# Transformer layer: softmax-feature linear attention and block-quantised gated feed-forward network

A Trainium2 kernel in raw Bass, and a series of changes to it. Each change is traced through the code, then its result is given.

Each engine has its own instruction stream in an `nc.Block`, and `run` unrolls token tiles of 128 rows, four to a step `i`, through `attention` and, 17 steps later, `ffn`. Attention projects with split high and low operands, takes a softmax of queries and keys per head, accumulates a key-value product in `pkv`, masks it into `kv_m` and folds it with `wo` into `pc`. The feed-forward part quantises activations in blocks of 16, applies a gated product and a down projection, and adds the result to `res`. Two layer norms run in row batches: the vector engine computes `rstd` and `nbias` by Newton steps, and the scalar engine's `normalise` applies them. Explicit semaphores, raised as the instructions that carry an increment finish, order the reuse of buffers and PSUM banks.

## The inputs

The reference program's inputs, by name, type and shape:

~~~text
L0_attn_hidden_states: float32 [16, 512, 256]
L0_attn_Wq: float32 [256, 256]
L0_attn_bq: float32 [256]
L0_attn_Wk: float32 [256, 256]
L0_attn_bk: float32 [256]
L0_attn_Wv: float32 [256, 256]
L0_attn_bv: float32 [256]
L0_attn_Wo: float32 [256, 256]
L0_attn_bo: float32 [256]
L0_ffn_w_gate: float32 [704, 256]
L0_ffn_w_up: float32 [704, 256]
L0_ffn_w_down: float32 [256, 704]
~~~

## The kernel

This version passes the check below. Parts that the changes do not touch are left out, as marked.

~~~python
from contextlib import ExitStack
import concourse.bass as bass
from concourse import mybir
F32 = mybir.dt.float32
F32R = mybir.dt.float32r
BF16 = mybir.dt.bfloat16
U8 = mybir.dt.uint8
U32 = mybir.dt.uint32
I32 = mybir.dt.int32
ALU = mybir.AluOpType
ACT = mybir.ActivationFunctionType
AX_X = mybir.AxisListType.X
P = 128
T = 4
HD = 16
BLK = 16
FEPS = 1e-6
LN_EPS = 1e-5
TINY = 1e-12
SHY = 1.0 + 2.0 ** -22
NEWTON = 3
BOWL = (4.0 / 3.0) ** 0.5
STEP = 8.0
FLOOR = 84.0
LN_OPS = 4 + 3 * NEWTON
LN_SLOTS = {1: (4,), 2: (1, 5), 3: (0, 3, 6), 4: (0, 2, 4, 6), 7: (0, 1, 2, 3, 4, 5, 6)}
LN_A = ((0, 24, 1, 32), (24, 40, 2, 72))
LN_B = ((0, 32, 2, 38), (32, 16, 2, 54), (48, 8, 4, 62), (56, 4, 7, 66), (60, 4, 7, 70))
def need(eng, sem, count):
    if not (isinstance(count, int) and count <= 0):
        eng.wait_ge(sem, count)
def layer_kernel(nc, x_tok, x_feat, Wq, bq, Wk, bk, Wv, bv, Wo, bo, w_ffn, I, out):
    D, TOK = x_feat.shape
    NT = TOK // P
    NS = NT // T
    KC = D // P
    HB = P // HD
    NH = D // HD
    NW = w_ffn.shape[0]
    IC = NW // 3
    IP = IC * P
    DC = IC // KC
    HALF = I // 2
    NB = I // BLK
    XB = D // BLK
    with ExitStack() as ctx:
        def sb(name, shape, dt=F32):
            return ctx.enter_context(nc.sbuf_tensor(name, shape, dt))
        def sem(name):
            return ctx.enter_context(nc.semaphore(name))
        res = sb("res", [P, NT * D])
        row_sum, row_sq = (sb(f"row_{k}", [P, 2 * NT]) for k in ("sum", "sq"))
        dump = sb("dump", [P, D])
        rstd = sb("rstd", [P, NT])
        nbias = sb("nbias", [P, NT])
        ln_v = sb("ln_v", [P, 10 * T])
        ln_h = sb("ln_h", [P, 10 * T], U32)
        ln_t = sb("ln_t", [P, 10 * T])
        ln_u = sb("ln_u", [P, 10 * T])
        ident = sb("ident", [P, P])
        mask = sb("mask", [P, KC, P])
        qkv_hi = sb("qkv_hi", [P, KC, 3 * D], F32R)
        qkv_lo = sb("qkv_lo", [P, KC, 3 * D], F32R)
        bias_b = sb("bias_b", [P, 2 * D])
        bias_r = sb("bias_r", [P, D], F32R)
        ones_r = sb("ones_r", [P, P], F32R)
        wo = sb("wo", [P, KC, D])
        bo_b = sb("bo_b", [P, D])
        wf_hi = sb("wf_hi", [P, KC, NW * P], F32R)
        wf_lo = sb("wf_lo", [P, KC, NW * P], F32R)
        SCRATCH = 15616
# ... lines 72 to 85 left out
        def cube(a, b):
            return part(a * b).rearrange("p (a b) -> p a b", a=a)
# ... lines 88 to 139 left out
        bank = [ctx.enter_context(nc.psum_tensor(f"bank{k}", [P, 512], F32)) for k in range(6)]
        wide = ctx.enter_context(nc.psum_tensor("wide", [P, 1024], F32))
# ... lines 142 to 158 left out
        e_max, e_s2s, e_invs, e_xns, e_ys, e_mgs, e_cs, e_gs, x_q = (
            sem(f"e_{k}") for k in "max s2 inv xn y mg c g q".split())
        x_t, x_hi, x_lo = sem("x_t"), sem("x_hi"), sem("x_lo")
        gu_a, gu_b, si_a, si_b, h_a, h_b, h_max, h_s2, h_inv, h_xn, h_y, h_mg, h_c, h_g, h_q = (
            sem(f"b_{k}") for k in
            "gua gub sia sib ha hb hmax hs2 hinv hxn hy hmg hc hg hq".split())
        h_t, h_hi, h_lo, d_s, y_s, y_sq, y_ln, y_o = (
            sem(f"b_{k}") for k in "ht hhi hlo d y ysq yln yo".split())
        block = ctx.enter_context(nc.Block())
        A_FROM, A_LOOP, A_TO = -1, (4, NS - 1), NS + 14
        B_FROM, B_TO = -2, NS + 3
        JOIN = NS + 1
        def ready(m, batches):
            starts = [start + -(-LN_OPS // pace) for _, _, pace, start in batches]
            spans = [later - start for start, later in zip(starts, starts[1:])] + [batches[-1][1]]
            return [(g, first + k) for g, (first, count, _, _) in enumerate(batches) for k in range(count)
                    if starts[g] + k * spans[g] // count == m]
        def ln_ops(k, m, batches):
            for g, (_, _, pace, start) in enumerate(batches):
                slots = LN_SLOTS[pace]
                if k in slots:
                    at = slots.index(k) + pace * (m - start)
                    if 0 <= at < LN_OPS:
                        yield at, g
        def live(i, t, ahead=0):
            return not isinstance(i, int) or 0 <= T * i + t + ahead < NT
        def live_seq(i, ahead=0, count=NS):
            return not isinstance(i, int) or 0 <= i + ahead < count
        def pair(i, t, ahead):
            return 2 * i + (t + ahead) // 2, (t + ahead) // 2 % 2
        def run(eng, attention, ffn):
            for i in range(A_FROM, JOIN + B_TO):
                for t in range(T):
                    if i < A_TO:
                        attention(i, [t])
                    if i - JOIN >= B_FROM:
                        ffn(i - JOIN, [t])
        def w_bank(i):
            return pkv if isinstance(i, int) and i > NS else pc
        def rows(m):
            return bass.ds(m * D, D)
        def heads(ap):
            return ap.rearrange("p (h d) -> p h d", d=HD)
        def blocks(ap):
            return ap.rearrange("p (b e) -> p b e", e=BLK)
        def over(ap, n, e=BLK):
            return ap.unsqueeze(2).broadcast_to((P, n, e))
        @block.sync
        def _(sp):
            def weights(k, w):
                sp.dma_start(w_qkv[:, :, k * D:(k + 1) * D],
                             w.rearrange("(c p) n -> p c n", p=P)).then_inc(ld_qkv[k], 16)
            def bias(k, b):
                sp.dma_start(bias_b[:, k * D:(k + 1) * D],
                             b.rearrange("(a n) -> a n", a=1).broadcast_to((P, D))).then_inc(ld_bias[0], 16)
# ... lines 214 to 253 left out
            for t in range(T):
                sp.wait_ge(st_out[t], 16 * NS)
        @block.gpsimd
        def _(pool):
            pool.memset(ident[:, :], 0.0).then_inc(consts, 1)
            pool.memset(mask[:, :, :], 1.0 / (1.0 + FEPS)).then_inc(consts, 1)
            pool.wait_ge(consts, 1)
            pool.affine_select(out=ident[:, :], in_=ident[:, :], compare_op=ALU.not_equal, fill=1.0,
                               base=0, pattern=[[-1, P]], channel_multiplier=1).then_inc(consts, 1)
            band = mask[:, :, :].rearrange("p c (h d) -> p c h d", d=HD)
            pool.wait_ge(consts, 2)
            pool.affine_select(out=band, in_=band, compare_op=ALU.is_ge, fill=0.0, base=0,
                               pattern=[[0, KC], [-HD, HB], [0, HD]], channel_multiplier=1).then_inc(consts, 1)
            pool.wait_ge(consts, 4)
            pool.affine_select(out=band, in_=band, compare_op=ALU.is_ge, fill=0.0, base=HD - 1,
                               pattern=[[0, KC], [HD, HB], [0, HD]], channel_multiplier=-1).then_inc(consts, 1)
            for b in range(2):
                pool.memset(prob[b][:, 0:NH, HD:], FEPS * FEPS / (1.0 + FEPS))
                pool.memset(prob[b][:, NH:, HD:], FEPS)
            pool.memset(bias_r[:, :].bitcast(F32), 0.0)
            pool.memset(ones_r[:, :].bitcast(F32), 0.0).then_inc(consts, 1)
            pool.wait_ge(consts, 6)
            pool.memset(ones_r[0:1, :].bitcast(F32), 1.0)
            pool.memset(ones_r[32:33, :].bitcast(F32), 1.0).then_inc(consts, 1)
            pool.wait_ge(consts, 7)
            pool.memset(hq[0][:, I:IP], 0.0)
            pool.memset(hq[1][:, I:IP], 0.0).then_inc(consts, 1)
            def attention(i, steps=range(T)):
                for t in steps:
                    m = T * i + t
                    if live(i, t, -2):
                        b = t % 2
                        need(pool, a_rec, m - 1)
                        need(pool, a_post, m - 3)
                        pool.tensor_tensor(heads(feat[b]), prob[b][:, :, 0:HD], over(hrec[b], 2 * NH, HD),
                                           ALU.mult).then_inc(a_feat, 1)
                    if live(i, t, 2):
                        s = (t + 2) % T
                        need(pool, a_xhi, m + 3)
                        need(pool, a_qkv, m + 2 - T + 1)
                        pool.tensor_tensor(xt_lo[s], xt_raw[s], xt_hi[s].bitcast(F32),
                                           ALU.subtract).then_inc(a_xlo, 1)
                    if live(i, t, -6):
                        s = (t - 6) % T
                        if isinstance(i, int) and i < A_LOOP[0]:
                            pool.wait_ge(ld_wo, 32)
                        need(pool, ld_x[s], 16 * (i - 1 if t >= 2 else i - 2) + 16)
                        need(pool, a_res, m - 6 - T + 1)
                        pool.tensor_tensor(x_bo[s], x_in[s], bo_b[:, :], ALU.add).then_inc(a_xbo, 1)
                    if t == 2 and live_seq(i, 0, NW):
                        need(pool, w_mgs, i + 1)
                        need(pool, w_gs, i)
                        pool.tensor_tensor(w_c, w_xn, w_mg, ALU.add).then_inc(w_cs, 1)
                    if t == 0 and live_seq(i, 0, NW):
                        need(pool, w_invs, i + 1)
                        need(pool, w_cs, i)
                        need(pool, w_ys, i)
                        pool.tensor_tensor(blocks(w_xn), blocks(w_raw), over(w_inv, XB), ALU.mult).then_inc(w_xns, 1)
                    if t == 3 and live_seq(i, 0, NW):
                        need(pool, w_t, i)
                        need(pool, w_scs, i + 1)
                        need(pool, w_gs, i + 1)
                        pool.tensor_tensor(blocks(w_q), blocks(w_g), over(w_sc, XB), ALU.mult).then_inc(w_qs, 1)
            def ffn(i, steps=range(T)):
                for t in steps:
                    m = T * i + t
                    b, b1 = t % 2, (t + 1) % 2
                    if isinstance(i, int) and (i, t) == (0, 0):
                        pool.wait_ge(a_feat, NT)
                        pool.wait_ge(a_post, NT)
                        pool.wait_ge(a_c, NS)
                    if live(i, t, -2):
                        need(pool, h_xn, m - 1)
                        need(pool, h_g, m - 3)
                        need(pool, h_mg, m - 1)
                        pool.tensor_tensor(hc[b], hxn[b], hmg[b], ALU.add).then_inc(h_c, 1)
                    if live(i, t, 2):
                        s = (t + 2) % T
                        p, e = pair(i, t, 2)
                        half = slice(t % 2 * D, (t % 2 + 1) * D)
                        scales = slice(t % 2 * XB, (t % 2 + 1) * XB)
                        need(pool, e_gs, p + 1)
                        need(pool, x_t, m + 2 - T + 1)
                        pool.tensor_tensor(blocks(xq[:, s * D:(s + 1) * D]), blocks(e_g[e][:, half]),
                                           over(e_s2[p % 3][:, scales], XB), ALU.mult).then_inc(x_q, 1)
                    if live(i, t, -1):
                        need(pool, h_q, m - 2)
                        need(pool, h_c, m - 2)
                        need(pool, h_y, m - 2)
                        need(pool, h_inv, m)
                        pool.tensor_tensor(blocks(hxn[b1]), blocks(hid[b1]), over(binv[b1], NB),
                                           ALU.mult).then_inc(h_xn, 1)
                    if live(i, t, -2):
                        need(pool, h_t, m - 3)
                        need(pool, h_g, m - 1)
                        pool.tensor_tensor(hq[b][:, 0:I].rearrange("p (a c e) -> p a c e", a=11, e=BLK),
                                           hg[b].rearrange("p (a c e) -> p a c e", a=11, e=BLK),
                                           bs2[b].unsqueeze(3).broadcast_to((P, 11, NB // 11, BLK)),
                                           ALU.mult).then_inc(h_q, 1)
                    if t % 2 == 0 and live(i, t, 6):
                        p, e = pair(i, t, 6)
                        need(pool, e_max, p + 1)
                        need(pool, e_invs, p - 2)
                        need(pool, x_q, 2 * (p - 2))
                        pool.tensor_scalar(e_s2[p % 3], e_mx[e], SHY / 6.0, TINY * SHY, ALU.mult, ALU.max).then_inc(e_s2s, 1)
                    if t % 2 and live(i, t, 5):
                        p, e = pair(i, t, 5)
                        need(pool, e_invs, p + 1)
                        need(pool, e_cs, p - 1)
                        need(pool, e_ys, p - 1)
                        pool.tensor_tensor(blocks(e_xn[e]), blocks(res[:, bass.ds(p * 2 * D, 2 * D)]),
                                           over(e_inv[e], 2 * XB), ALU.mult).then_inc(e_xns, 1)
            run(pool, attention, ffn)
        @block.scalar
        def _(act):
# ... lines 369 to 377 left out
            def seed(n):
                act.activation(pqk[n % 2][:, :], bias_b[:, 0:2 * D], ACT.Copy).then_inc(a_seed, 1)
# ... lines 380 to 389 left out
            def squares(n, norm, added, sq):
                at = bass.ds(n + norm * NT, 1)
                if norm == 1 and n == 0:
                    act.wait_ge(a_sq, NT)
                need(act, sq, n)
                need(act, added, n + 1)
                act.activation(dump[:, :], res[:, rows(n)], ACT.Square, bias=row_sum[:, at], scale=-1.0 * D,
                               accum_out=row_sq[:, at]).then_inc(sq, 1)
            def normalise(n, dst, ln, count, done):
                need(act, ln, count)
                act.activation(dst, res[:, rows(n)], ACT.Identity, bias=nbias[:, bass.ds(n, 1)],
                               scale=rstd[:, bass.ds(n, 1)]).then_inc(done, 1)
            def attention(i, steps=range(T)):
                for t in steps:
                    m = T * i + t
                    b1 = (t - 1) % 2
                    def q_hi():
                        s = (t - 3) % T
                        need(act, a_post, m - 2)
                        need(act, a_out, m - 3 - T + 1)
                        act.activation(qt_hi[s], pqt[b1][:, 0:KC * P].rearrange("p (c n) -> p c n", c=KC),
                                       ACT.Copy).then_inc(a_qhi, 1)
                    if live(i, t, -1):
                        need(act, a_qkv, m)
                        need(act, a_post, m - 2)
                        act.activation(v_sb[b1], pv[:, 0:D], ACT.Copy).then_inc(a_v, 1)
                    if t == 1 and live_seq(i, 0, NW):
                        need(act, w_mgs, i)
                        need(act, w_xns, i + 1)
                        act.activation(w_y, w_xn, ACT.Square, scale=BOWL).then_inc(w_ys, 1)
                        need(act, w_cs, i)
                        need(act, w_gs, i)
                        need(act, w_ys, i + 1)
                        act.activation(w_mg, w_y, ACT.Copy, bias=FLOOR, scale=STEP).then_inc(w_mgs, 1)
                    if t == 1 and live_seq(i, 0, NW) and live_seq(i, 1, NW):
                        need(act, w_max, i + 1)
                        need(act, w_xns, i + 1)
                        act.dma_start(w_raw, w_ffn.rearrange("j p n -> (j p) n")[bass.ds((i + 1) * P, P), :]
                                      ).then_inc(ld_w, 16)
                    if t < 3 and live(i, t, -3):
                        q_hi()
                    if live(i, t, -1):
                        need(act, a_sub, m)
                        act.activation(prob[b1][:, :, 0:HD], prob[b1][:, :, 0:HD], ACT.Exp).then_inc(a_exp, 1)
                    if m >= 1 and live(i, t, 1):
                        need(act, a_sub, m)
                        seed(m + 1)
                    if t == 3 and live(i, t, -3):
                        q_hi()
                    if m + 2 >= 2 and live(i, t, 2):
                        x_hi_step(m + 2)
                    if t == 2 and live_seq(i, -1):
                        need(act, a_c, i)
                        need(act, a_out, T * (i - 1))
                        act.activation(c_hi[:, :, :], pc.rearrange("p (c n) -> p c n", c=KC),
                                       ACT.Copy).then_inc(a_chi, 1)
                    if t == 0 and live_seq(i, -1, NW):
                        need(act, w_t, i)
                        act.activation(wf_hi[:, :, bass.ds((i - 1) * P, P)],
                                       w_bank(i)[:, 0:D].rearrange("p (c n) -> p c n", c=KC), ACT.Copy).then_inc(w_his, 1)
                    if live(i, t, -8):
                        squares(m - 8, 0, a_res, a_sq)
                    for g, n in ready(m, LN_A):
                        normalise(n, res[:, rows(n)], a_ln, LN_OPS * (g + 1), a_x1)
            def ffn(i, steps=range(T)):
                for t in steps:
                    m = T * i + t
                    b, b1 = t % 2, (t + 1) % 2
                    if isinstance(i, int) and (i, t) == (-1, 3):
                        act.wait_ge(a_qkv, NT)
                        act.wait_ge(a_xlo, NT)
                    if isinstance(i, int) and (i, t) == (0, 0):
                        act.wait_ge(a_feat, NT)
                        act.wait_ge(a_post, NT)
                        act.wait_ge(a_c, NS)
                    if isinstance(i, int) and (i, t) == (0, 3):
                        act.wait_ge(a_out, NT)
                        act.wait_ge(a_qlo, NT)
                    if live(i, t, -1):
                        need(act, gu_b, m)
                        need(act, h_b, m - 1)
                        act.activation(gated[1], pg[1][:, 0:HALF], ACT.Silu).then_inc(si_b, 1)
                    if t % 2 == 0 and live(i, t, 4):
                        p, e = pair(i, t, 4)
                        need(act, e_xns, p + 1)
                        need(act, e_mgs, p - 1)
                        act.activation(e_y[e], e_xn[e], ACT.Square, scale=BOWL).then_inc(e_ys, 1)
                    if live(i, t, -6):
                        squares(m - 6, 1, y_s, y_sq)
                    for g, n in ready(m, LN_B):
                        need(act, st_out[n % T], 16 * (n // T))
                        normalise(n, o_t[n % T], y_ln, LN_OPS * (g + 1), y_o)
                    if live(i, t):
                        need(act, gu_a, m + 1)
                        need(act, h_a, m)
                        act.activation(gated[0], pg[0][:, 0:HALF], ACT.Silu).then_inc(si_a, 1)
                    if live(i, t, -3):
                        need(act, h_t, m - 2)
                        need(act, d_s, m - 4)
                        act.activation(hqt_hi[b1][:, :, :], wide[:, 0:IP].rearrange("p (c n) -> p c n", c=IC),
                                       ACT.Copy).then_inc(h_hi, 1)
                    if live(i, t, 1):
                        need(act, x_t, m + 2)
                        need(act, gu_b, m)
                        act.activation(xqt_hi[b1][:, :, :], pxt[:, 0:KC * P].rearrange("p (c n) -> p c n", c=KC),
                                       ACT.Copy).then_inc(x_hi, 1)
                    if t % 2 == 0 and live(i, t, 4):
                        p, e = pair(i, t, 4)
                        need(act, e_ys, p + 1)
                        need(act, e_cs, p - 1)
                        need(act, e_gs, p - 1)
                        act.activation(e_mg[e], e_y[e], ACT.Copy, bias=FLOOR, scale=STEP).then_inc(e_mgs, 1)
                    if live(i, t, -1):
                        need(act, h_xn, m)
                        need(act, h_mg, m - 2)
                        act.activation(hy[b1], hxn[b1], ACT.Square, scale=BOWL).then_inc(h_y, 1)
                    if live(i, t, -1):
                        need(act, h_y, m)
                        need(act, h_c, m - 2)
                        need(act, h_g, m - 2)
                        act.activation(hmg[b1], hy[b1], ACT.Copy, bias=FLOOR, scale=STEP).then_inc(h_mg, 1)
            run(act, attention, ffn)
        @block.vector
        def _(dve):
# ... lines 514 to 517 left out
                                  ALU.subtract).then_inc(wq_lo_s, 1)
            dve.wait_ge(consts, 6)
            dve.wait_ge(ld_bias[1], 16)
            dve.tensor_copy(bias_r[0:1, :], bias_f[0:1, :]).then_inc(bias_s, 1)
            dve.tensor_copy(bias_r[32:33, :], bias_f[32:33, :]).then_inc(bias_s, 1)
            dve.wait_ge(bias_s, 2)
            dve.tensor_tensor(bias_r[32:33, :], bias_f[32:33, :], bias_r[32:33, :].bitcast(F32),
                              ALU.subtract).then_inc(bias_s, 1)
            def layer_norm(k, g, batches, norm, done, sq):
                n, count = batches[g][0:2]
                at = slice(n, n + count)
                stat = slice(n + norm * NT, n + count + norm * NT)
                v, h, t_, u = (x[:, 0:count] for x in (ln_v, ln_h, ln_t, ln_u))
                y = rstd[:, at]
                if k == 0:
                    if norm == 1:
                        dve.wait_ge(a_x1, n + count)
                    dve.wait_ge(sq, n + count)
                    op = dve.tensor_scalar(v, row_sq[:, stat], 1.0 / D ** 3, LN_EPS, ALU.mult, ALU.add)
                else:
                    dve.wait_ge(done, g * LN_OPS + k)
                    if k == 1:
                        op = dve.tensor_scalar(h, v.bitcast(U32), 1, None, ALU.logical_shift_right)
                    elif k == 2:
                        op = dve.tensor_scalar(y.bitcast(I32), h, -1.0, float(0x5F3759DF), ALU.mult, ALU.add)
                    elif k == LN_OPS - 1:
                        op = dve.scalar_tensor_tensor(nbias[:, at], row_sum[:, stat], -1.0 / D, y, ALU.mult, ALU.mult)
                    elif k % 3 == 0:
                        op = dve.scalar_tensor_tensor(t_, y, -0.5, y, ALU.mult, ALU.mult)
                    elif k % 3 == 1:
                        op = dve.tensor_tensor(u, t_, v, ALU.mult)
                    else:
                        op = dve.scalar_tensor_tensor(y, u, 1.5, y, ALU.add, ALU.mult)
                op.then_inc(done, 1)
            def attention(i, steps=range(T)):
                for t in steps:
                    m = T * i + t
                    b, b1 = t % 2, (t - 1) % 2
                    def ln(k):
                        for at, g in ln_ops(k, m, LN_A):
                            layer_norm(at, g, LN_A, 0, a_ln, a_sq)
                    def q_lo():
                        s = (t - 3) % T
                        need(dve, a_qhi, m - 2)
                        need(dve, a_out, m - 3 - T + 1)
                        dve.tensor_tensor(qt_lo[s], pqt[b1][:, 0:KC * P].rearrange("p (c n) -> p c n", c=KC),
                                          qt_hi[s].bitcast(F32), ALU.subtract).then_inc(a_qlo, 1)
                    def residual():
                        need(dve, a_xbo, m - 6)
# ... lines 567 to 574 left out
                    if t == 3 and live_seq(i, 1, NW):
# ... lines 576 to 578 left out
                        dve.tensor_reduce(w_mx, blocks(w_raw), axis=AX_X, op=ALU.max,
                                          apply_absolute_value=True).then_inc(w_max, 1)
                    if t == 3 and live_seq(i, 0, NW):
                        need(dve, w_cs, i + 1)
                        need(dve, w_qs, i)
                        dve.tensor_tensor(w_g, w_c, w_mg, ALU.subtract).then_inc(w_gs, 1)
                    if live(i, t):
                        need(dve, a_qk, m + 1)
                        need(dve, a_sub, m - 1)
                        dve.tensor_reduce(hmax[b], heads(pqk[b][:, :]), axis=AX_X, op=ALU.max).then_inc(a_max, 1)
                    ln(1)
                    if t == 3 and live_seq(i, 1, NW):
                        need(dve, w_max, i + 2)
                        need(dve, w_invs, i + 1)
                        dve.tensor_scalar(w_s2, w_mx, SHY / 6.0, TINY * SHY, ALU.mult, ALU.max).then_inc(w_s2s, 1)
                    if t == 0 and live_seq(i, 0, NW):
                        need(dve, w_max, i + 1)
                        need(dve, w_qs, i)
                        dve.tensor_scalar(w_sc, w_mx, 1.0 / (6.0 * SHY), TINY / SHY, ALU.mult, ALU.max).then_inc(w_scs, 1)
                    if live(i, t, -1):
                        if (i, t) == (0, 1):
                            dve.wait_ge(consts, 6)
                        need(dve, a_exp, m)
                        need(dve, a_rec, m - 2)
                        dve.tensor_reduce(hsum[b1], prob[b1], axis=AX_X, op=ALU.add).then_inc(a_sum, 1)
                    if t == 3 and live(i, t, -7):
                        residual()
# ... lines 606 to 613 left out
                                          ALU.subtract).then_inc(a_sub, 1)
                    ln(4)
                    if live(i, t, -1):
                        need(dve, a_sum, m)
                        need(dve, a_feat, m - 2)
                        dve.reciprocal(hrec[b1], hsum[b1]).then_inc(a_rec, 1)
                    if t == 1 and live_seq(i, -1):
                        need(dve, a_post, T * i)
                        need(dve, a_c, i - 1)
                        dve.tensor_tensor(kv_m, pkv[:, 0:KC * P].rearrange("p (c n) -> p c n", c=KC),
                                          mask[:, :, :], ALU.mult).then_inc(a_kvm, 1)
                    ln(5)
                    if t == 3 and live_seq(i, 1, NW):
                        need(dve, w_s2s, i + 2)
                        need(dve, w_xns, i + 1)
                        dve.reciprocal(w_inv, w_s2).then_inc(w_invs, 1)
                    if t == 0 and live_seq(i, -1, NW):
                        need(dve, w_his, i)
                        dve.tensor_tensor(wf_lo[:, :, bass.ds((i - 1) * P, P)],
                                          w_bank(i)[:, 0:D].rearrange("p (c n) -> p c n", c=KC),
# ... lines 634 to 641 left out
            def ffn(i, steps=range(T)):
                for t in steps:
# ... lines 644 to 648 left out
                    if isinstance(i, int) and (i, t) == (0, 0):
                        dve.wait_ge(a_feat, NT)
                        dve.wait_ge(a_post, NT)
                        dve.wait_ge(a_c, NS)
                    if isinstance(i, int) and (i, t) == (0, 3):
                        dve.wait_ge(a_out, NT)
                    if isinstance(i, int) and (i, t) == (0, 2):
                        dve.wait_ge(a_res, NT)
                    even, odd = t % 2 == 0, t % 2 == 1
                    def ln(k):
                        for at, g in ln_ops(k, m, LN_B):
                            layer_norm(at, g, LN_B, 1, y_ln, y_sq)
                    if even and live(i, t, 6):
                        p, e = pair(i, t, 6)
                        if isinstance(i, int):
                            dve.wait_ge(a_x1, 2 * p + 2)
                        need(dve, e_s2s, p - 1)
                        dve.tensor_reduce(e_mx[e], blocks(res[:, bass.ds(p * 2 * D, 2 * D)]), axis=AX_X,
                                          op=ALU.max, apply_absolute_value=True).then_inc(e_max, 1)
                    if live(i, t, -1):
                        need(dve, si_b, m)
                        need(dve, h_xn, m - 2)
                        dve.tensor_tensor(hid[b1][:, HALF:I], gated[1], pu[1][:, 0:HALF], ALU.mult).then_inc(h_b, 1)
                    ln(0)
                    if live(i, t, -5):
                        need(dve, d_s, m - 4)
                        dve.scalar_tensor_tensor(res[:, rows(m - 5)], pd[:, 0:D], 1.0, res[:, rows(m - 5)], ALU.mult, ALU.add,
                                                 accum_out=row_sum[:, NT + m - 5:NT + m - 4]).then_inc(y_s, 1)
                    if live(i, t, -1):
                        need(dve, h_b, m)
                        need(dve, h_s2, m - 2)
                        dve.tensor_reduce(bmx[b1][:, NB // 2:NB], blocks(hid[b1][:, HALF:I]), axis=AX_X, op=ALU.max,
                                          apply_absolute_value=True).then_inc(h_max, 1)
                    ln(1)
                    if odd and live(i, t, 5):
                        p, e = pair(i, t, 5)
# ... lines 685 to 687 left out
                    if odd and live(i, t, 3):
                        p, e = pair(i, t, 3)
                        need(dve, e_mgs, p + 1)
                        need(dve, e_gs, p - 1)
                        dve.tensor_tensor(e_c[e], e_xn[e], e_mg[e], ALU.add).then_inc(e_cs, 1)
                    if live(i, t, -1):
                        need(dve, h_max, 2 * m)
                        need(dve, h_inv, m - 2)
                        need(dve, h_q, m - 2)
                        dve.tensor_scalar(bs2[b1], bmx[b1], SHY / 6.0, TINY * SHY, ALU.mult, ALU.max).then_inc(h_s2, 1)
                    ln(2)
                    if live(i, t, -1):
                        need(dve, h_s2, m)
                        need(dve, h_xn, m - 2)
                        dve.reciprocal(binv[b1], bs2[b1]).then_inc(h_inv, 1)
                    if live(i, t, -2):
                        need(dve, h_c, m - 1)
                        need(dve, h_q, m - 3)
                        dve.tensor_tensor(hg[b], hc[b], hmg[b], ALU.subtract).then_inc(h_g, 1)
                    ln(3)
                    if live(i, t):
                        need(dve, si_a, m + 1)
                        need(dve, h_xn, m - 1)
                        dve.tensor_tensor(hid[b][:, 0:HALF], gated[0], pu[0][:, 0:HALF], ALU.mult).then_inc(h_a, 1)
                    ln(4)
                    if live(i, t, -3):
                        need(dve, h_hi, m - 2)
                        need(dve, d_s, m - 4)
                        dve.tensor_tensor(hqt_lo[b1][:, :, :], wide[:, 0:IP].rearrange("p (c n) -> p c n", c=IC),
                                          hqt_hi[b1][:, :, :].bitcast(F32), ALU.subtract).then_inc(h_lo, 1)
                    if live(i, t):
                        need(dve, h_a, m + 1)
                        need(dve, h_s2, m - 1)
                        dve.tensor_reduce(bmx[b][:, 0:NB // 2], blocks(hid[b][:, 0:HALF]), axis=AX_X, op=ALU.max,
                                          apply_absolute_value=True).then_inc(h_max, 1)
                    ln(5)
                    if live(i, t, 1):
                        need(dve, x_hi, m + 2)
                        need(dve, gu_b, m)
                        dve.tensor_tensor(xqt_lo[b1][:, :, :], pxt[:, 0:KC * P].rearrange("p (c n) -> p c n", c=KC),
                                          xqt_hi[b1][:, :, :].bitcast(F32), ALU.subtract).then_inc(x_lo, 1)
                    ln(6)
                    if odd and live(i, t, 3):
# ... lines 731 to 736 left out
        def _(pe):
            def three(dst, x_hi_ap, x_lo_ap, w_hi_ap, w_lo_ap, chunks, first=True):
                terms = [(x, w, c) for c in range(chunks)
                         for x, w in ((x_hi_ap, w_hi_ap), (x_hi_ap, w_lo_ap), (x_lo_ap, w_hi_ap))]
# ... lines 741 to 745 left out
            for b in range(2):
                for c in range(2):
                    last = pe.matmul(pqk[b][:, c * D:(c + 1) * D], ident[:, :], mask[:, :, :],
                                     start=c == 0, stop=True, skip_group_check=True)
                last.then_inc(opened, 1)
            pe.wait_ge(wq_lo_s, 2)
            def qkv(dst, t, lo, hi):
                return three(dst, lambda c: xt_hi[t][:, c, :], lambda c: xt_lo[t][:, c, :],
                             lambda c: qkv_hi[:, c, lo:hi], lambda c: qkv_lo[:, c, lo:hi], KC, first=False)
            def attention(i, steps=range(T)):
                for t in steps:
                    m = T * i + t
                    b = t % 2
                    def out_step():
                        s = (t - 7) % T
                        need(pe, a_qlo, m - 6)
                        need(pe, a_clo, i - 1 if t < 3 else i)
                        need(pe, a_res, m - 7)
                        three(po[:, 0:D], lambda c: qt_hi[s][:, c, :], lambda c: qt_lo[s][:, c, :],
                              lambda c: c_hi[:, c, :], lambda c: c_lo[:, c, :], KC).then_inc(a_out, 1)
                    if t < 3 and live(i, t, -7):
                        out_step()
                    if live(i, t):
                        need(pe, a_xlo, m + 1)
                        need(pe, a_seed, m + 1)
                        qkv(pqk[b][:, :], t, 0, 2 * D).then_inc(a_qk, 1)
                    if t == 3 and live(i, t, -7):
                        out_step()
                    if t == 0 and live_seq(i, -1, NW):
                        need(pe, w_qs, i)
                        need(pe, a_clo, min(i - 2, NS) if isinstance(i, int) else i - 2)
                        for c in range(KC):
                            last = pe.transpose(w_bank(i)[:, c * P:(c + 1) * P], w_q[:, c * P:(c + 1) * P], ident[:, :])
                        last.then_inc(w_t, 1)
                    if live(i, t):
                        if isinstance(i, int) and (i, t) == (0, 0):
                            pe.wait_ge(wq_lo_s, 3)
                            pe.wait_ge(consts, 7)
                            pe.wait_ge(bias_s, 3)
                        need(pe, a_v, m)
                        pe.matmul(pv[:, 0:D], ones_r[:, :], bias_r[:, :], start=True, stop=False,
                                  skip_group_check=True)
                        qkv(pv[:, 0:D], t, 2 * D, 3 * D).then_inc(a_qkv, 1)
                    if t == 2 and live_seq(i, -1):
                        if isinstance(i, int) and i < A_LOOP[0]:
                            pe.wait_ge(ld_wo, 32)
                        need(pe, a_kvm, i)
                        need(pe, w_los, min(i, NW) if isinstance(i, int) else i)
                        for c in range(KC):
                            last = pe.matmul(pc[:, c * D:(c + 1) * D], kv_m[:, c, :], wo[:, c, :],
                                             start=True, stop=True)
                        last.then_inc(a_c, 1)
                    if live(i, t, -2):
                        s = (t - 2) % T
                        need(pe, a_feat, m - 1)
                        need(pe, a_v, m - 1)
                        need(pe, a_qlo, m - 3)
                        if s == 0:
                            need(pe, a_kvm, i)
                        for c in range(KC):
                            pe.transpose(pqt[b][:, c * P:(c + 1) * P], feat[b][:, c * P:(c + 1) * P], ident[:, :])
                        for c in range(KC):
                            last = pe.matmul(pkv[:, c * P:(c + 1) * P], v_sb[b][:, c * P:(c + 1) * P],
                                             feat[b][:, D + c * P:D + (c + 1) * P],
                                             start=s == 0 and c == 0, stop=s == T - 1, skip_group_check=True)
                        last.then_inc(a_post, 1)
            def gate_up(h, b):
                for dst, at in ((pg[h], 0), (pu[h], IP)):
                    cols = slice(at + h * HALF, at + (h + 1) * HALF)
                    last = three(dst[:, 0:HALF], lambda c: xqt_hi[b][:, c, :], lambda c: xqt_lo[b][:, c, :],
                                 lambda c: wf_hi[:, c, cols], lambda c: wf_lo[:, c, cols], KC)
                return last
            def down(w):
                return lambda k: w[:, k // DC, 2 * IP + (k % DC) * D:2 * IP + (k % DC + 1) * D]
            def ffn(i, steps=range(T)):
                for t in steps:
                    m = T * i + t
                    b, b1 = t % 2, (t + 1) % 2
                    if isinstance(i, int) and (i, t) == (-1, 3):
                        pe.wait_ge(a_qlo, NT)
                    if isinstance(i, int) and (i, t) == (0, 0):
                        pe.wait_ge(a_sub, NT)
                        pe.wait_ge(a_v, NT)
                        pe.wait_ge(w_los, 2 * IC)
                    if isinstance(i, int) and (i, t) == (0, 3):
                        pe.wait_ge(a_res, NT)
                        pe.wait_ge(a_clo, NS)
                        pe.wait_ge(w_los, NS)
                        pe.wait_ge(consts, 8)
                    if isinstance(i, int) and (i, t) == (1, 0):
                        pe.wait_ge(w_los, NW)
                    if live(i, t):
                        need(pe, x_lo, m + 1)
                        need(pe, h_a, m)
                        gate_up(0, b).then_inc(gu_a, 1)
                    if live(i, t, -3):
                        need(pe, h_q, m - 2)
                        need(pe, h_lo, m - 3)
                        for c in range(IC):
                            last = pe.transpose(wide[:, c * P:(c + 1) * P], hq[b1][:, c * P:(c + 1) * P], ident[:, :])
                        last.then_inc(h_t, 1)
                    if live(i, t, 1):
                        s = (t + 1) % T
                        need(pe, x_q, m + 2)
                        need(pe, x_lo, m + 1)
                        for c in range(KC):
                            last = pe.transpose(pxt[:, c * P:(c + 1) * P],
                                                xq[:, s * D + c * P:s * D + (c + 1) * P], ident[:, :])
                        last.then_inc(x_t, 1)
                    if live(i, t, -4):
                        need(pe, h_lo, m - 3)
                        need(pe, y_s, m - 4)
                        three(pd[:, 0:D], lambda c: hqt_hi[b][:, c, :], lambda c: hqt_lo[b][:, c, :],
                              down(wf_hi), down(wf_lo), IC).then_inc(d_s, 1)
                    if live(i, t):
                        need(pe, h_b, m)
                        gate_up(1, b).then_inc(gu_b, 1)
            run(pe, attention, ffn)
_ATTN = [f"L0_attn_{n}" for n in ("Wq", "bq", "Wk", "bk", "Wv", "bv", "Wo", "bo")]
# ... lines 865 to 872 left out
def kernel(**inputs):
# ... lines 874 to 884 left out
    args = [nc.dram_tensor(n, a.shape, mybir.dt.from_np(a.dtype), kind="ExternalInput").ap()
            for n, a in arrays.items()]
    out = nc.dram_tensor("out", tokens.shape, F32, kind="ExternalOutput").ap()
# ... lines 888 to 891 left out
~~~

## The check

Each version is built for the chip and then run in the instruction-level simulator with its race detector on. The run must end, and the outputs must be finite and agree with the reference within bounds. A version can fail by a data race (a PSUM bank conflict among them), a semaphore race, a deadlock, NaN or inf, wrong values, a read of memory that it has not written, or a refusal by the build. The simulator fills memory that was never written with NaN and refuses most reads of bytes that still belong to an earlier tile.

## Change 1, to the kernel above

~~~diff
--- before.py
+++ after.py
@@ -23,9 +23,9 @@
 STEP = 8.0
 FLOOR = 84.0
 LN_OPS = 4 + 3 * NEWTON
-LN_SLOTS = {1: (4,), 2: (1, 5), 3: (0, 3, 6), 4: (0, 2, 4, 6), 7: (0, 1, 2, 3, 4, 5, 6)}
-LN_A = ((0, 24, 1, 32), (24, 40, 2, 72))
-LN_B = ((0, 32, 2, 38), (32, 16, 2, 54), (48, 8, 4, 62), (56, 4, 7, 66), (60, 4, 7, 70))
+LN_SLOTS = {2: (1, 5), 3: (0, 3, 6), 4: (0, 2, 4, 6), 7: (0, 1, 2, 3, 4, 5, 6)}
+LN_A = ((0, 32, 2), (32, 16, 2), (48, 16, 4))
+LN_B = ((0, 32, 2), (32, 16, 2), (48, 8, 4), (56, 4, 7), (60, 4, 7))
 def need(eng, sem, count):
     if not (isinstance(count, int) and count <= 0):
         eng.wait_ge(sem, count)
@@ -53,10 +53,10 @@
         dump = sb("dump", [P, D])
         rstd = sb("rstd", [P, NT])
         nbias = sb("nbias", [P, NT])
-        ln_v = sb("ln_v", [P, 10 * T])
-        ln_h = sb("ln_h", [P, 10 * T], U32)
-        ln_t = sb("ln_t", [P, 10 * T])
-        ln_u = sb("ln_u", [P, 10 * T])
+        ln_v = sb("ln_v", [P, 8 * T])
+        ln_h = sb("ln_h", [P, 8 * T], U32)
+        ln_t = sb("ln_t", [P, 8 * T])
+        ln_u = sb("ln_u", [P, 8 * T])
         ident = sb("ident", [P, P])
         mask = sb("mask", [P, KC, P])
         qkv_hi = sb("qkv_hi", [P, KC, 3 * D], F32R)
@@ -165,19 +165,19 @@
         h_t, h_hi, h_lo, d_s, y_s, y_sq, y_ln, y_o = (
             sem(f"b_{k}") for k in "ht hhi hlo d y ysq yln yo".split())
         block = ctx.enter_context(nc.Block())
-        A_FROM, A_LOOP, A_TO = -1, (4, NS - 1), NS + 14
-        B_FROM, B_TO = -2, NS + 3
+        A_FROM, A_LOOP, A_TO = -1, (4, NS - 1), NS + 7
+        B_FROM, B_LOOP, B_TO = -2, (6, NS - 2), NS + 3
         JOIN = NS + 1
-        def ready(m, batches):
-            starts = [start + -(-LN_OPS // pace) for _, _, pace, start in batches]
-            spans = [later - start for start, later in zip(starts, starts[1:])] + [batches[-1][1]]
-            return [(g, first + k) for g, (first, count, _, _) in enumerate(batches) for k in range(count)
-                    if starts[g] + k * spans[g] // count == m]
-        def ln_ops(k, m, batches):
-            for g, (_, _, pace, start) in enumerate(batches):
+        A_LN, B_LN = 8, 6
+        def ready(m, batches, lag):
+            spans = [count for _, count, _ in batches[1:]] + [batches[-1][1]]
+            return [(g, first + k) for g, (first, count, pace) in enumerate(batches) for k in range(count)
+                    if first + count + lag + -(-LN_OPS // pace) + k * spans[g] // count == m]
+        def ln_ops(k, m, batches, lag):
+            for g, (first, count, pace) in enumerate(batches):
                 slots = LN_SLOTS[pace]
                 if k in slots:
-                    at = slots.index(k) + pace * (m - start)
+                    at = slots.index(k) + pace * (m - first - count - lag)
                     if 0 <= at < LN_OPS:
                         yield at, g
         def live(i, t, ahead=0):
@@ -187,12 +187,21 @@
         def pair(i, t, ahead):
             return 2 * i + (t + ahead) // 2, (t + ahead) // 2 % 2
         def run(eng, attention, ffn):
-            for i in range(A_FROM, JOIN + B_TO):
+            for i in range(A_FROM, A_LOOP[0]):
+                attention(i)
+            for i in range(*A_LOOP):
+                attention(i)
+            for i in range(A_LOOP[1], A_TO):
                 for t in range(T):
-                    if i < A_TO:
-                        attention(i, [t])
+                    attention(i, [t])
                     if i - JOIN >= B_FROM:
                         ffn(i - JOIN, [t])
+            for i in range(A_TO - JOIN, B_LOOP[0]):
+                ffn(i)
+            for i in range(*B_LOOP):
+                ffn(i)
+            for i in range(B_LOOP[1], B_TO):
+                ffn(i)
         def w_bank(i):
             return pkv if isinstance(i, int) and i > NS else pc
         def rows(m):
@@ -449,7 +458,7 @@
                                        w_bank(i)[:, 0:D].rearrange("p (c n) -> p c n", c=KC), ACT.Copy).then_inc(w_his, 1)
                     if live(i, t, -8):
                         squares(m - 8, 0, a_res, a_sq)
-                    for g, n in ready(m, LN_A):
+                    for g, n in ready(m, LN_A, A_LN):
                         normalise(n, res[:, rows(n)], a_ln, LN_OPS * (g + 1), a_x1)
             def ffn(i, steps=range(T)):
                 for t in steps:
@@ -476,7 +485,7 @@
                         act.activation(e_y[e], e_xn[e], ACT.Square, scale=BOWL).then_inc(e_ys, 1)
                     if live(i, t, -6):
                         squares(m - 6, 1, y_s, y_sq)
-                    for g, n in ready(m, LN_B):
+                    for g, n in ready(m, LN_B, B_LN):
                         need(act, st_out[n % T], 16 * (n // T))
                         normalise(n, o_t[n % T], y_ln, LN_OPS * (g + 1), y_o)
                     if live(i, t):
@@ -524,7 +533,7 @@
             dve.tensor_tensor(bias_r[32:33, :], bias_f[32:33, :], bias_r[32:33, :].bitcast(F32),
                               ALU.subtract).then_inc(bias_s, 1)
             def layer_norm(k, g, batches, norm, done, sq):
-                n, count = batches[g][0:2]
+                n, count, _ = batches[g]
                 at = slice(n, n + count)
                 stat = slice(n + norm * NT, n + count + norm * NT)
                 v, h, t_, u = (x[:, 0:count] for x in (ln_v, ln_h, ln_t, ln_u))
@@ -554,7 +563,7 @@
                     m = T * i + t
                     b, b1 = t % 2, (t - 1) % 2
                     def ln(k):
-                        for at, g in ln_ops(k, m, LN_A):
+                        for at, g in ln_ops(k, m, LN_A, A_LN):
                             layer_norm(at, g, LN_A, 0, a_ln, a_sq)
                     def q_lo():
                         s = (t - 3) % T
@@ -656,7 +665,7 @@
                         dve.wait_ge(a_res, NT)
                     even, odd = t % 2 == 0, t % 2 == 1
                     def ln(k):
-                        for at, g in ln_ops(k, m, LN_B):
+                        for at, g in ln_ops(k, m, LN_B, B_LN):
                             layer_norm(at, g, LN_B, 1, y_ln, y_sq)
                     if even and live(i, t, 6):
                         p, e = pair(i, t, 6)
~~~

The change derives layer-norm start steps from row counts and a lag, gives the last `LN_A` batch pace 4, spaces `normalise` by the next batch's count, shrinks the `ln_*` scratch, and splits `run` into phases. Two things are to be checked: whether an `a_x1` count implies the `res` rows `e_mx` reads are normalised, and whether each `st_out` wait before writing `o_t` depends only on rows already issued.

`LN_A` starts `normalise` at steps 47, 63 and 76, with spans of 16. At 76 to 78 two batches meet, and the scalar engine issues rows 45, 48, 46, 49, 47, 50. The count 48 is thus reached before row 47 is done, while pair 23 reads rows 46 and 47 on that count. It does so only in `ffn` step 40. By step 39 the vector engine has waited for `si_a` 40, an increment far behind attention's last step, 91, in a queue that the Trainium skill's PSUM page calls strict FIFO. The read is ordered.

`LN_B` starts at 45, 61, 66, 68 and 72, with spans 16, 8, 4, 4, 4. Step 66 issues rows 42, 43, then 48; row 44 belongs to step 67.

Row 48 waits for `st_out[0]` at 16 * 12 = 192. Rows 0, 4, ..., 40 give eleven stores, 176. The twelfth is row 44's, which has to follow that row's `normalise`. `y_o` stands at 44, and row 44's `normalise` is queued behind the wait. Scalar engine and store wait for each other.

Verdict: it deadlocks.

Result: the version deadlocked.

~~~text
DeadlockException: Deadlock detected!
simulate(): machine quiescent with 5 timeline(s) still parked — deadlock:
  Core 0: ACT waits for SP, SP waits for ACT.
  Core 0: ACT is stuck at I-5635 (EventSemaphore, just before kernel.py:409): st_out0 (Sem106) is 176 and must be >= 192. SP I-458 (DMACopy, kernel.py:260) would add 16, but SP is stuck at it; 4 more instructions would add to it.
  Core 0: SP is stuck at I-458 (DMACopy, kernel.py:260): b_yo (Sem196) is 44 and must be >= 45. ACT I-5636 (Activation, kernel.py:409) would add 1, but comes 1 instruction after I-5635, where ACT is stuck; 19 more instructions would add to it.
[cut]
~~~

## Change 2, to the kernel above

~~~diff
--- before.py
+++ after.py
@@ -672,7 +672,7 @@
                     ln(0)
                     if live(i, t, -5):
                         need(dve, d_s, m - 4)
-                        dve.scalar_tensor_tensor(res[:, rows(m - 5)], pd[:, 0:D], 1.0, res[:, rows(m - 5)], ALU.mult, ALU.add,
+                        dve.scalar_tensor_tensor(res[:, rows(m - 5)], pd[:, 0:D], SHY ** -4, res[:, rows(m - 5)], ALU.mult, ALU.add,
                                                  accum_out=row_sum[:, NT + m - 5:NT + m - 4]).then_inc(y_s, 1)
                     if live(i, t, -1):
                         need(dve, h_b, m)
@@ -694,7 +694,7 @@
                         need(dve, h_max, 2 * m)
                         need(dve, h_inv, m - 2)
                         need(dve, h_q, m - 2)
-                        dve.tensor_scalar(bs2[b1], bmx[b1], SHY / 6.0, TINY * SHY, ALU.mult, ALU.max).then_inc(h_s2, 1)
+                        dve.tensor_scalar(bs2[b1], bmx[b1], SHY / 6.0, TINY * SHY ** 3, ALU.mult, ALU.max).then_inc(h_s2, 1)
                     ln(2)
                     if live(i, t, -1):
                         need(dve, h_s2, m)
~~~

The change multiplies the down-projection result in `pd` by `SHY ** -4` instead of 1.0 as it is added to `res`, and raises the floor under `bs2` from `TINY * SHY` to `TINY * SHY ** 3`. Two things are to be checked: whether the rescaled sum in `res` agrees with the reference within bounds, and whether the floor keeps `binv` finite and quantised blocks of `hid` correct.

`SHY` is 1 + 2^-22, so `SHY ** -4` is about 1 - 2^-20, a shift of 9.5e-7, eight times 2^-23. In the kernel above the factors already cancel, `bs2` carrying `SHY` and `w_sc` its inverse, so this shift is the whole deviation. It enters after the last quantisation: only `squares`, `layer_norm` and `normalise` follow, with no rounding threshold to amplify it. `accum_out` sums the same rescaled row that `squares` reads, so mean and variance stay consistent. For scale, the Trainium skill's ScalarE page measures `exp`, used in attention, at up to 165 spacings off. The sum agrees with the reference.

The floor moves from 1e-12 by a factor of about 1 + 2^-21. `ALU.max` picks it only where a block's maximum lies below about 6e-12; every other `bs2` is unchanged. `binv` is then about 1e12, finite in fp32, and an all-zero block gives 0 in `hxn`. `hq` multiplies by the same `bs2`, so division and rescaling match. `y_s` and `h_s2` still gain one per instruction, and no wait changes.

Verdict: it passes the check.

Result: the version passed the check.

## Change 3, to the kernel above

~~~diff
--- before.py
+++ after.py
@@ -23,9 +23,9 @@
 STEP = 8.0
 FLOOR = 84.0
 LN_OPS = 4 + 3 * NEWTON
-LN_SLOTS = {1: (4,), 2: (1, 5), 3: (0, 3, 6), 4: (0, 2, 4, 6), 7: (0, 1, 2, 3, 4, 5, 6)}
-LN_A = ((0, 24, 1, 32), (24, 40, 2, 72))
-LN_B = ((0, 32, 2, 38), (32, 16, 2, 54), (48, 8, 4, 62), (56, 4, 7, 66), (60, 4, 7, 70))
+LN_SLOTS = {2: (1, 5), 3: (0, 3, 6), 4: (0, 2, 4, 6), 7: (0, 1, 2, 3, 4, 5, 6)}
+LN_A = ((0, 32, 2), (32, 16, 2), (48, 16, 4))
+LN_B = ((0, 32, 2), (32, 16, 2), (48, 8, 4), (56, 4, 7), (60, 4, 7))
 def need(eng, sem, count):
     if not (isinstance(count, int) and count <= 0):
         eng.wait_ge(sem, count)
@@ -53,10 +53,10 @@
         dump = sb("dump", [P, D])
         rstd = sb("rstd", [P, NT])
         nbias = sb("nbias", [P, NT])
-        ln_v = sb("ln_v", [P, 10 * T])
-        ln_h = sb("ln_h", [P, 10 * T], U32)
-        ln_t = sb("ln_t", [P, 10 * T])
-        ln_u = sb("ln_u", [P, 10 * T])
+        ln_v = sb("ln_v", [P, 8 * T])
+        ln_h = sb("ln_h", [P, 8 * T], U32)
+        ln_t = sb("ln_t", [P, 8 * T])
+        ln_u = sb("ln_u", [P, 8 * T])
         ident = sb("ident", [P, P])
         mask = sb("mask", [P, KC, P])
         qkv_hi = sb("qkv_hi", [P, KC, 3 * D], F32R)
@@ -165,19 +165,20 @@
         h_t, h_hi, h_lo, d_s, y_s, y_sq, y_ln, y_o = (
             sem(f"b_{k}") for k in "ht hhi hlo d y ysq yln yo".split())
         block = ctx.enter_context(nc.Block())
-        A_FROM, A_LOOP, A_TO = -1, (4, NS - 1), NS + 14
-        B_FROM, B_TO = -2, NS + 3
+        A_FROM, A_LOOP, A_TO = -1, (4, NS - 1), NS + 7
+        B_FROM, B_LOOP, B_TO = -2, (6, NS - 2), NS + 3
         JOIN = NS + 1
-        def ready(m, batches):
-            starts = [start + -(-LN_OPS // pace) for _, _, pace, start in batches]
+        A_LN, B_LN = 8, 6
+        def ready(m, batches, lag):
+            starts = [first + count + lag + -(-LN_OPS // pace) for first, count, pace in batches]
             spans = [later - start for start, later in zip(starts, starts[1:])] + [batches[-1][1]]
-            return [(g, first + k) for g, (first, count, _, _) in enumerate(batches) for k in range(count)
+            return [(g, first + k) for g, (first, count, _) in enumerate(batches) for k in range(count)
                     if starts[g] + k * spans[g] // count == m]
-        def ln_ops(k, m, batches):
-            for g, (_, _, pace, start) in enumerate(batches):
+        def ln_ops(k, m, batches, lag):
+            for g, (first, count, pace) in enumerate(batches):
                 slots = LN_SLOTS[pace]
                 if k in slots:
-                    at = slots.index(k) + pace * (m - start)
+                    at = slots.index(k) + pace * (m - first - count - lag)
                     if 0 <= at < LN_OPS:
                         yield at, g
         def live(i, t, ahead=0):
@@ -187,12 +188,21 @@
         def pair(i, t, ahead):
             return 2 * i + (t + ahead) // 2, (t + ahead) // 2 % 2
         def run(eng, attention, ffn):
-            for i in range(A_FROM, JOIN + B_TO):
+            for i in range(A_FROM, A_LOOP[0]):
+                attention(i)
+            for i in range(*A_LOOP):
+                attention(i)
+            for i in range(A_LOOP[1], A_TO):
                 for t in range(T):
-                    if i < A_TO:
-                        attention(i, [t])
+                    attention(i, [t])
                     if i - JOIN >= B_FROM:
                         ffn(i - JOIN, [t])
+            for i in range(A_TO - JOIN, B_LOOP[0]):
+                ffn(i)
+            for i in range(*B_LOOP):
+                ffn(i)
+            for i in range(B_LOOP[1], B_TO):
+                ffn(i)
         def w_bank(i):
             return pkv if isinstance(i, int) and i > NS else pc
         def rows(m):
@@ -449,7 +459,7 @@
                                        w_bank(i)[:, 0:D].rearrange("p (c n) -> p c n", c=KC), ACT.Copy).then_inc(w_his, 1)
                     if live(i, t, -8):
                         squares(m - 8, 0, a_res, a_sq)
-                    for g, n in ready(m, LN_A):
+                    for g, n in ready(m, LN_A, A_LN):
                         normalise(n, res[:, rows(n)], a_ln, LN_OPS * (g + 1), a_x1)
             def ffn(i, steps=range(T)):
                 for t in steps:
@@ -476,7 +486,7 @@
                         act.activation(e_y[e], e_xn[e], ACT.Square, scale=BOWL).then_inc(e_ys, 1)
                     if live(i, t, -6):
                         squares(m - 6, 1, y_s, y_sq)
-                    for g, n in ready(m, LN_B):
+                    for g, n in ready(m, LN_B, B_LN):
                         need(act, st_out[n % T], 16 * (n // T))
                         normalise(n, o_t[n % T], y_ln, LN_OPS * (g + 1), y_o)
                     if live(i, t):
@@ -524,7 +534,7 @@
             dve.tensor_tensor(bias_r[32:33, :], bias_f[32:33, :], bias_r[32:33, :].bitcast(F32),
                               ALU.subtract).then_inc(bias_s, 1)
             def layer_norm(k, g, batches, norm, done, sq):
-                n, count = batches[g][0:2]
+                n, count, _ = batches[g]
                 at = slice(n, n + count)
                 stat = slice(n + norm * NT, n + count + norm * NT)
                 v, h, t_, u = (x[:, 0:count] for x in (ln_v, ln_h, ln_t, ln_u))
@@ -554,7 +564,7 @@
                     m = T * i + t
                     b, b1 = t % 2, (t - 1) % 2
                     def ln(k):
-                        for at, g in ln_ops(k, m, LN_A):
+                        for at, g in ln_ops(k, m, LN_A, A_LN):
                             layer_norm(at, g, LN_A, 0, a_ln, a_sq)
                     def q_lo():
                         s = (t - 3) % T
@@ -656,7 +666,7 @@
                         dve.wait_ge(a_res, NT)
                     even, odd = t % 2 == 0, t % 2 == 1
                     def ln(k):
-                        for at, g in ln_ops(k, m, LN_B):
+                        for at, g in ln_ops(k, m, LN_B, B_LN):
                             layer_norm(at, g, LN_B, 1, y_ln, y_sq)
                     if even and live(i, t, 6):
                         p, e = pair(i, t, 6)
~~~

The change derives layer-norm starts from row counts and a lag, still computes `ready` spans from differences between consecutive batch starts, shrinks the `ln_*` scratch, lowers `A_TO`, and splits `run` into phases. Two things are to be checked: whether every `LN_A` row's `normalise` step falls before `A_TO`, and whether `ready` issues rows in the order that the `a_x1`, `y_o` and `st_out` counts assume.

`LN_OPS` is 13, `A_LN` is 8 and `NS` is 16, so attention ends at `i` = 22, `m` = 91. `LN_A` gives starts of 47, 63 and 76 and spans of 16, 13 and 16. Rows 0 to 31 fall at steps 47 to 62, rows 32 to 47 at 63 to 75, and rows 48 to 63 at 76 to 91. The last row fits, and `a_x1` reaches 64. The vector work of these batches, with `ln` called at all seven slots as in `ffn`, occupies steps 40 to 46, 56 to 62 and 72 to 75, each ahead of its `normalise` rows, and 32 scratch columns match the largest count.

Within a batch `k * spans[g] // count` stays below the span, so every row precedes the next batch's start and rows ascend. An `a_x1` count of `2 * p + 2` therefore covers rows 0 to 2p + 1.

`LN_B` has starts 45, 61, 66, 68, 72 and spans 16, 5, 2, 4, 4; row 63 falls at step 75, the last of `B_TO`. Row n's `st_out[n % T]` wait counts rows n - 4, n - 8 and so on, all issued earlier, and `y_o` grows in the same order.

Verdict: it passes the check.

Result: the version passed the check.

## Change 4, on top of change 3

~~~diff
--- before.py
+++ after.py
@@ -17,6 +17,7 @@
 FEPS = 1e-6
 LN_EPS = 1e-5
 TINY = 1e-12
+KVW = 64
 SHY = 1.0 + 2.0 ** -22
 NEWTON = 3
 BOWL = (4.0 / 3.0) ** 0.5
@@ -280,6 +281,7 @@
             for b in range(2):
                 pool.memset(prob[b][:, 0:NH, HD:], FEPS * FEPS / (1.0 + FEPS))
                 pool.memset(prob[b][:, NH:, HD:], FEPS)
+            pool.memset(kv_m, 0.0)
             pool.memset(bias_r[:, :].bitcast(F32), 0.0)
             pool.memset(ones_r[:, :].bitcast(F32), 0.0).then_inc(consts, 1)
             pool.wait_ge(consts, 6)
@@ -815,9 +817,11 @@
                         for c in range(KC):
                             pe.transpose(pqt[b][:, c * P:(c + 1) * P], feat[b][:, c * P:(c + 1) * P], ident[:, :])
                         for c in range(KC):
-                            last = pe.matmul(pkv[:, c * P:(c + 1) * P], v_sb[b][:, c * P:(c + 1) * P],
-                                             feat[b][:, D + c * P:D + (c + 1) * P],
-                                             start=s == 0 and c == 0, stop=s == T - 1, skip_group_check=True)
+                            for k in range(0, P, KVW):
+                                at = slice(c * P + k, c * P + k + KVW)
+                                last = pe.matmul(pkv[k:k + KVW, c * KVW:(c + 1) * KVW], v_sb[b][:, at],
+                                                 feat[b][:, D + at.start:D + at.stop], start=s == 0 and c == 0,
+                                                 stop=s == T - 1, skip_group_check=True, tile_position=(0, k))
                         last.then_inc(a_post, 1)
             def gate_up(h, b):
                 for dst, at in ((pg[h], 0), (pu[h], IP)):
~~~

The change computes the key-value product as 64-wide diagonal blocks in `KC * KVW` columns of `pkv`, and zeroes `kv_m` once on the pool engine. Two things are to be checked: whether the `memset` of `kv_m` is ordered before the vector engine's first write there, and whether the `tensor_tensor` filling `kv_m` reads `pkv` in the layout the matmuls write.

`pool.memset(kv_m, 0.0)` has no increment of its own. It precedes the first `ones_r` memset, whose increment is the sixth on `consts`; each GpSimd core takes instructions in order, and one completes when all eight cores have finished. The vector engine passes `dve.wait_ge(consts, 6)` before `attention`, and first writes `kv_m` at `i` = 1, `t` = 1. The memset is ordered ahead.

The new matmuls write `pkv[k:k + KVW, c * KVW:(c + 1) * KVW]` for `k` of 0 and 64: all 128 partitions, but only columns 0 to KC * 64 - 1. Of the other printed tensor-engine writes, the transposes into `w_bank(i)` use `pkv` only for `i` above 16.

The `tensor_tensor` still reads `pkv[:, 0:KC * P]`, up to column KC * 128 - 1. After `a_post` 4 it takes the upper half of that range, which the four accumulated tiles never wrote. The layout differs too: on partitions 64 to 127 `mask` keeps columns 64 to 127 of chunk 0, while that block sits in columns 0 to 63. The read covers unwritten PSUM, and a chip would compute wrong products.

Verdict: it reads memory that it has not written, or goes out of bounds.

Result: the version read memory that it had not written, or went out of bounds.

~~~text
RuntimeError: Attempt to read data for psum tensor bank5 (id: 6) accessed memory that's partially uninitialized
~~~

## Change 5, on top of change 3

~~~diff
--- before.py
+++ after.py
@@ -17,6 +17,7 @@
 FEPS = 1e-6
 LN_EPS = 1e-5
 TINY = 1e-12
+KVW = 64
 SHY = 1.0 + 2.0 ** -22
 NEWTON = 3
 BOWL = (4.0 / 3.0) ** 0.5
@@ -630,8 +631,12 @@
                     if t == 1 and live_seq(i, -1):
                         need(dve, a_post, T * i)
                         need(dve, a_c, i - 1)
-                        dve.tensor_tensor(kv_m, pkv[:, 0:KC * P].rearrange("p (c n) -> p c n", c=KC),
-                                          mask[:, :, :], ALU.mult).then_inc(a_kvm, 1)
+                        for k in range(0, P, KVW):
+                            at = slice(k, k + KVW)
+                            op = dve.tensor_tensor(kv_m[at, :, at],
+                                                   pkv[at, 0:KC * KVW].rearrange("p (c n) -> p c n", c=KC),
+                                                   mask[at, :, at], ALU.mult)
+                        op.then_inc(a_kvm, 1)
                     ln(5)
                     if t == 3 and live_seq(i, 1, NW):
                         need(dve, w_s2s, i + 2)
@@ -815,9 +820,11 @@
                         for c in range(KC):
                             pe.transpose(pqt[b][:, c * P:(c + 1) * P], feat[b][:, c * P:(c + 1) * P], ident[:, :])
                         for c in range(KC):
-                            last = pe.matmul(pkv[:, c * P:(c + 1) * P], v_sb[b][:, c * P:(c + 1) * P],
-                                             feat[b][:, D + c * P:D + (c + 1) * P],
-                                             start=s == 0 and c == 0, stop=s == T - 1, skip_group_check=True)
+                            for k in range(0, P, KVW):
+                                at = slice(c * P + k, c * P + k + KVW)
+                                last = pe.matmul(pkv[k:k + KVW, c * KVW:(c + 1) * KVW], v_sb[b][:, at],
+                                                 feat[b][:, D + at.start:D + at.stop], start=s == 0 and c == 0,
+                                                 stop=s == T - 1, skip_group_check=True, tile_position=(0, k))
                         last.then_inc(a_post, 1)
             def gate_up(h, b):
                 for dst, at in ((pg[h], 0), (pu[h], IP)):
~~~

The change computes the key-value product as 64-wide diagonal blocks packed into `KC * KVW` columns of `pkv`, and masks each block into the matching diagonal part of `kv_m` with two vector instructions. Two things are to be checked: whether every element of `kv_m` read by the matmul into `pc` has been written, and whether each `start` in `pkv` preserves the other blocks' accumulation.

The two vector instructions write `kv_m[at, :, at]` for `at` of 0 to 63 and of 64 to 127. In each 128 by 128 chunk that is two of four 64 by 64 blocks: partitions 0 to 63 with columns 64 to 127, and partitions 64 to 127 with columns 0 to 63, get nothing. The version it starts from wrote all of `kv_m` in one instruction, zeros from `mask` included. The pool engine's set-up fills `ident`, `mask`, `prob`, `bias_r`, `ones_r` and `hq`, not `kv_m`.

At `i` = 1, `t` = 2 the tensor engine waits for `a_kvm` 1 and takes `kv_m[:, c, :]` whole as its operand for `pc`. The wait covers both vector writes, but half of the operand has no write to wait for. Those elements enter the sum over partitions, so on a chip stale bytes would spoil `pc`.

In `pkv`, `start` is set at `s == 0 and c == 0` for both `k`. By the Trainium skill's PSUM page it clears bits only in the quadrants written, 0 and 1 or 2 and 3, so each block accumulates correctly. The unwritten half of `kv_m` decides.

Verdict: it reads memory that it has not written, or goes out of bounds.

Result: the version read memory that it had not written, or went out of bounds.

~~~text
RuntimeError: Attempt to read data for sbuf tensor scratch (id: 27) accessed memory that's partially uninitialized
~~~
